# A change to a kernel

A Trainium2 kernel in raw Bass. Each change is traced through the code before it is run; then its result is given, and at the end why.

## The inputs

The reference program's inputs, by name, type and shape:

~~~text
x: float32 [6250, 96]
src: int32 [100000]
dst: int32 [100000]
edge_attr_32: float32 [100000, 32]
edge_weight: float32 [100000]
L0_gnn_mW1: float32 [128, 96]
L0_gnn_mb1: float32 [96]
L0_gnn_mW2: float32 [96, 96]
L0_gnn_mb2: float32 [96]
L0_gnn_gW1: float32 [128, 96]
L0_gnn_gb1: float32 [96]
L0_gnn_gW2: float32 [96, 1]
L0_gnn_gb2: float32 [1]
L0_gnn_uW1: float32 [192, 96]
L0_gnn_ub1: float32 [96]
L0_gnn_uW2: float32 [96, 96]
L0_gnn_ub2: float32 [96]
L0_gnn_ln_g: float32 [96]
L0_gnn_ln_b: float32 [96]
L1_gnn_W: float32 [96, 96]
L1_gnn_b: float32 [96]
~~~

## The kernel

This version passes the check below. Lines that stand in the diff are not repeated here, as marked.

~~~python
import concourse.bass as bass
from concourse import mybir
from contextlib import ExitStack
P = 128
N, E = 6250, 100000
ND, ED = 96, 32
TG = 8
GE = TG * P
TURNS = -(-E // (2 * GE))
NG = 2 * TURNS
NT = NG * TG
NB = -(-N // P)
NP = NB * P
W = 80
NW = -(-NP // W)
AW = NP + 2 * W
VC = ND + 2
HC = 2 * ND
LAG = 2
EPS = 1e-5
ROOT_SEED = float(0x5F3759DF)
assert ND + ED == P and NB == TURNS
def gnn_kernel(nc, t, out):
    fp32, i32, bf16 = mybir.dt.float32, mybir.dt.int32, mybir.dt.bfloat16
    ALU = mybir.AluOpType
    ACT = mybir.ActivationFunctionType
    AX = mybir.AxisListType.X
    ds = bass.ds
    x1s_table = nc.dram_tensor("x1s_table", [NP, ND], fp32, kind="Internal").ap()
    ctx = ExitStack()
    with ctx:
        def sb(name, shape, dt=fp32):
            return ctx.enter_context(nc.sbuf_tensor(name, shape, dt))
        def sem(name):
            return ctx.enter_context(nc.semaphore(name))
        ident = sb("ident", [P, P])
        before = sb("before", [P, NG])
        ones = sb("ones", [P, P])
        ones_b = sb("ones_b", [P, P], bf16)
        iota_w = sb("iota_w", [P, W])
        iota_i = sb("iota_i", [P, W], i32)
        win_i = sb("win_i", [P, NW], i32)
        win_off = sb("win_off", [P, NW])
        due_i = sb("due_i", [P, 1], i32)
        due = sb("due", [P, 1])
        pick_w = sb("pick_w", [P, 1])
        w1 = sb("w1", [P, HC])
        b1 = sb("b1", [3, 2, HC])
        b1_rest = sb("b1_rest", [3, 2, HC])
        b1_part = sb("b1_part", [3, 2, HC])
        b1_sum = sb("b1_sum", [3, 2, HC])
        b1_hi = sb("b1_hi", [3, 2, HC], bf16)
        b1_split = sb("b1_split", [P, 2, HC], bf16)
        gw2 = sb("gw2", [P, ND])
        gb2 = sb("gb2", [P, 1])
        half_gb2 = sb("half_gb2", [P, 1])
        mw2 = sb("mw2", [ND + 1, ND])
        uw1x = sb("uw1x", [ND + 1, ND])
        uw1a = sb("uw1a", [ND, ND])
        uw2 = sb("uw2", [ND + 1, ND])
        w_gcn = sb("w_gcn", [ND, ND])
        ln_g = sb("ln_g", [P, ND])
        ln_b = sb("ln_b", [P, ND])
        b_gcn = sb("b_gcn", [P, ND])
        dst_rows = sb("dst_rows", [NG, GE], i32)
        lo = sb("lo", [NG, 1])
        hi = sb("hi", [NG, 1])
        reach = sb("reach", [NG, 1])
        crossed = sb("crossed", [NG, NW])
        extra = sb("extra", [NG, 1])
        spread = sb("spread", [NG, 3 * NG + 1])
        lo_all = sb("lo_all", [P, NG])
        steer = sb("steer", [1, 3 * NG + 1], i32)
        dst_i = sb("dst_i", [P, NT], i32)
        dst_rel = sb("dst_rel", [P, NT])
        weight = sb("weight", [P, NT])
        x_t = sb("x_t", [ND + 1, NP])
        x_nat = sb("x_nat", [P, NB, ND])
        x1b = sb("x1b", [P, NB, ND])
        dinv = sb("dinv", [P, NB])
        acc1 = sb("acc1", [VC, AW])
        acc2 = sb("acc2", [ND, AW])
        idx = [sb(f"idx{u}", [P, TG], i32) for u in range(2)]
        rows = [sb(f"rows{u}", [P, TG, ND]) for u in range(2)]
        feat = [sb(f"feat{u}", [P, GE]) for u in range(2)]
        hid = [sb(f"hid{u}", [P, TG, HC]) for u in range(2)]
        vals = [sb(f"vals{u}", [P, TG, VC]) for u in range(2)]
        hot = [sb(f"hot{u}", [P, TG, W]) for u in range(2)]
        logit = [sb(f"logit{u}", [P, TG]) for u in range(2)]
        squash = [sb(f"squash{u}", [P, TG]) for u in range(2)]
        prod = sb("prod", [P, TG, ND])
        far_rel = sb("far_rel", [P, TG])
        far_hot = sb("far_hot", [P, TG, W])
        agg_t = sb("agg_t", [ND, P])
# ... lines 95 to 108 stand in the diff
        ps_xt = [psum(f"ps_xt{k}") for k in range(2)]
        ps_hid = [psum(f"ps_hid{k}") for k in range(2)]
        ps_win = [psum(f"ps_win{k}") for k in range(2)]
        ps_bt = psum("ps_bt")
# ... lines 113 to 118 stand in the diff
        s_fill = sem("s_fill")
        s_chain = sem("s_chain")
        s_spread = sem("s_spread")
        s_bcast = sem("s_bcast")
        s_steer = sem("s_steer")
        s_bias = sem("s_bias")
        s_idx = [sem(f"s_idx{u}") for u in range(2)]
        s_edge = [sem(f"s_edge{u}") for u in range(2)]
        s_rows = [sem(f"s_rows{u}") for u in range(2)]
        s_xt = sem("s_xt")
        s_feat = sem("s_feat")
        s_pre = sem("s_pre")
        s_gelu = sem("s_gelu")
        s_logit = sem("s_logit")
        s_squash = sem("s_squash")
        s_vals = sem("s_vals")
        s_win = sem("s_win")
        s_acc = sem("s_acc")
        s_far_hot = sem("s_far_hot")
        s_far_win = sem("s_far_win")
        s_wsum = sem("s_wsum")
        s_agg = sem("s_agg")
        s_aggc = sem("s_aggc")
        s_upre = sem("s_upre")
        s_ugelu = sem("s_ugelu")
        s_upd = sem("s_upd")
        s_updr = sem("s_updr")
        s_xs = sem("s_xs")
        s_xst = sem("s_xst")
        s_xstc = sem("s_xstc")
        s_xsw = sem("s_xsw")
        s_idx2 = [sem(f"s_idx2{u}") for u in range(2)]
        s_rows2 = [sem(f"s_rows2{u}") for u in range(2)]
        s_hot2 = sem("s_hot2")
        s_win2 = [sem(f"s_win2{u}") for u in range(2)]
        s_acc2 = sem("s_acc2")
        s_far_hot2 = sem("s_far_hot2")
        s_far_win2 = sem("s_far_win2")
        s_sum2 = sem("s_sum2")
        s_fin = sem("s_fin")
        s_finr = sem("s_finr")
        s_y = sem("s_y")
        s_out = sem("s_out")
        def at(eng, place):
            return place if isinstance(place, int) else eng.snap(place)
# ... lines 164 to 206 stand in the diff
        out_view = out.rearrange("(b p) c -> p b c", p=P)
        def flat(ap):
            return ap.rearrange("p a b -> p (a b)")
        WTS = [(w1[:, 0:ND], t["mW1"]), (w1[:, ND:HC], t["gW1"]),
               (b1[:, 0, 0:ND], t["mb1_3"]), (b1[:, 0, ND:HC], t["gb1_3"]),
               (b1[:, 1, 0:ND], t["mb1_3"]), (b1[:, 1, ND:HC], t["gb1_3"]),
               (gw2[:, :], t["gW2"]), (gb2[:, :], t["gb2"]),
               (mw2[0:ND, :], t["mW2"]), (mw2[ND:ND + 1, :], t["mb2"]),
               (uw1x[0:ND, :], t["uW1"][0:ND, :]), (uw1x[ND:ND + 1, :], t["ub1"]),
               (uw1a[:, :], t["uW1"][ND:HC, :]),
# ... lines 217 to 223 stand in the diff
            def load_idx(i, u):
                g = at(sp, 2 * i + u)
                wait(sp, s_xt, 2 * g - 2)
                sp.dma_start(idx[u][:, :], src_view[:, ds(g, 1), :].rearrange("p o c -> p (o c)")).then_inc(s_idx[u], 16)
            def load_edges(i, u):
# ... lines 229 to 235 stand in the diff
                load_edges(i, u)
            load_idx(0, 0)
# ... lines 238 to 270 stand in the diff
                pool.wait_ge(*known)
                pool.wait_ge(idx_sem[u], landed)
                for k in range(TG):
                    nc.gpsimd.indirect_dma_start(
                        out=place[u][:, k, :], out_offset=None, in_=table,
                        in_offset=bass.IndirectOffsetOnAxis(ap=idx[u][:, k:k + 1], axis=0)).then_inc(rows_sem[u], 16)
            def const(ins):
                ins.then_inc(s_const, 1)
                return 1
            n_const = 0
            gathers(16, 0, t["x_nat"], rows, s_idx, s_rows, (s_idx[0], 16))
            n_const += const(nc.gpsimd.memset(ident[:, :], 0.0))
            n_const += const(nc.gpsimd.memset(ones[:, :], 1.0))
            n_const += const(nc.gpsimd.memset(ones_b[:, :], 1.0))
            n_const += const(nc.gpsimd.iota(iota_i[:, :], [[1, W]], base=0, channel_multiplier=0))
            n_const += const(nc.gpsimd.iota(win_i[:, :], [[W, NW]], base=0, channel_multiplier=0))
            n_const += const(nc.gpsimd.iota(due_i[:, :], [[0, 1]], base=-P * (LAG - 1), channel_multiplier=P // 2))
            pool.wait_ge(s_const, n_const)
            n_const += const(nc.gpsimd.affine_select(out=ident[:, :], in_=ident[:, :], compare_op=ALU.not_equal, fill=1.0,
                                                     base=0, pattern=[[-1, P]], channel_multiplier=1))
            n_const += const(nc.gpsimd.affine_select(out=before[:, :], in_=ones[:, 0:NG], compare_op=ALU.is_gt, fill=0.0,
                                                     base=0, pattern=[[1, NG]], channel_multiplier=-1))
            n_const += const(nc.gpsimd.affine_select(out=pick_w[:, :], in_=ones[:, 0:1], compare_op=ALU.is_gt, fill=0.0,
                                                     base=-ND, pattern=[[0, 1]], channel_multiplier=1))
            assert n_const == N_CONST
            gathers(16, 1, t["x_nat"], rows, s_idx, s_rows, (s_idx[1], 16))
            with pool.Fori(32, 16 * TURNS + 1, 16) as landed:
                for u in range(2):
                    gathers(landed, u, t["x_nat"], rows, s_idx, s_rows, (s_idx[u], 16))
            pool.wait_ge(s_xsw, 16 * NB)
            with pool.Fori(16, 16 * TURNS + 1, 16) as landed:
                for u in range(2):
                    gathers(landed, u, x1s_table, rows, s_idx2, s_rows2, (s_xsw, 16 * NB))
        @block.tensor
        def _(pe):
# ... lines 306 to 320 stand in the diff
                    with pe.Fori(1, more + 1) as w:
                        pe.wait_ge(far_hot_sem, done + w)
                        for k in range(TG):
# ... lines 324 to 333 stand in the diff
                    if k % (TG // 2) == 0:
                        wait(pe, s_feat, 2 * g - 1 + k // (TG // 2))
# ... lines 336 to 343 stand in the diff
                    if j % 2 == 0:
                        pe.wait_ge(s_feat, 2 * g + j // 2 + 1)
                    wait(pe, s_gelu, 4 * g + j - 1)
                    nc.tensor.matmul(ps_hid[j % 2][:, 0:2 * HC], ones_b[:, :], flat(b1_split[:, :, :]), start=True, stop=False)
                    for q in range(2):
                        k = 2 * j + q
# ... lines 350 to 363 stand in the diff
                nc.tensor.matmul(ps_bt[0:ND, P:2 * P], uw1a[:, :], agg_t[:, :], start=False, stop=True).then_inc(s_upre, 1)
                wait(pe, s_updr, b)
                pe.wait_ge(s_wsum, b + 1)
                nc.tensor.matmul(ps_bn[:, ND:ND + 1], wsum[ND:VC, :], pick_w[ND:VC, :], start=True, stop=True)
# ... lines 368 to 394 stand in the diff
                    nc.scalar.activation(feat[u][0:ND, 4 * P * m:4 * P * (m + 1)], ps_xt[m][0:ND, :], ACT.Copy).then_inc(s_feat, 1)
                wait(act, s_vals, g - 1)
# ... lines 397 to 402 stand in the diff
                wait(act, s_upd, b)
                act.wait_ge(s_agg, b + 1)
                nc.scalar.activation(agg_t[:, :], ps_bt[0:ND, 0:P], ACT.Copy).then_inc(s_aggc, 1)
                nc.scalar.activation(wsum[ND:VC, :], acc1[ND:VC, ds(P * b, P)], ACT.Copy).then_inc(s_wsum, 1)
# ... lines 407 to 416 stand in the diff
                    act.wait_ge(s_acc2, NG)
                else:
# ... lines 419 to 432 stand in the diff
                ins.then_inc(s_chain, 1)
                dve.wait_ge(s_chain, chain[0])
            dve.wait_ge(s_win_in, 16)
            nc.vector.tensor_reduce(lo[:, :], dst_rows[:, :], AX, ALU.min)
            link(nc.vector.tensor_reduce(hi[:, :], dst_rows[:, :], AX, ALU.max))
            link(nc.vector.tensor_tensor(reach[:, :], hi[:, :], lo[:, :], ALU.subtract))
            dve.wait_ge(s_const, N_CONST)
            nc.vector.tensor_copy(iota_w[:, :], iota_i[:, :])
            nc.vector.tensor_copy(due[:, :], due_i[:, :])
            link(nc.vector.tensor_copy(win_off[:, :], win_i[:, :]))
            link(nc.vector.tensor_scalar(crossed[:, 1:NW], win_off[0:NG, 1:NW], reach[:, :], None, ALU.is_le))
# ... lines 444 to 450 stand in the diff
            link(nc.vector.tensor_copy(lo_all[:, :], ps_bn[:, 0:NG]))
            dve.wait_ge(s_dst, 32)
            link(nc.vector.tensor_tensor(dst_rel[:, :].rearrange("p (g k) -> p g k", k=TG),
# ... lines 454 to 461 stand in the diff
                link(nc.vector.tensor_scalar(b1_part[:, :, :], b1_hi[:, :, :], ident[0:3, k:k + 1], None, ALU.mult))
                if k == 0:
                    link(nc.vector.tensor_copy(b1_sum[:, :, :], b1_part[:, :, :]))
                else:
                    link(nc.vector.tensor_tensor(b1_sum[:, :, :], b1_sum[:, :, :], b1_part[:, :, :], ALU.add))
# ... lines 467 to 475 stand in the diff
                return nc.vector.tensor_tensor(
                    place[:, :, :], over_window(rel),
# ... lines 478 to 490 stand in the diff
                        nc.vector.drain()
                        nc.vector.tensor_scalar(far_rel[:, :], dst_rel[:, ds(TG * g, TG)], win_off[:, ds(w, 1)], None,
                                                ALU.subtract)
                        nc.vector.drain()
                        if weigh:
                            one_hot(far_hot, far_rel[:, :])
                            nc.vector.drain()
                            weigh_hot(far_hot, g).then_inc(far_hot_sem, 1)
                        else:
                            one_hot(far_hot, far_rel[:, :]).then_inc(far_hot_sem, 1)
                        dve.wait_ge(far_win_sem, done + w)
                        node = nc.s_assert_within(dve.snap(first_node + w * W), 0, AW - W)
# ... lines 503 to 511 stand in the diff
                nc.vector.tensor_scalar(r.bitcast(i32), s.bitcast(i32), -1.0, ROOT_SEED, ALU.mult, ALU.add)
                for _ in range(3):
                    nc.vector.drain()
                    nc.vector.scalar_tensor_tensor(s, r, -0.5, r, ALU.mult, ALU.mult)
                    nc.vector.drain()
                    nc.vector.tensor_tensor(s, s, v, ALU.mult)
# ... lines 518 to 603 stand in the diff
    import concourse.bacc as bacc
    from concourse import mybir as mb
    from concourse.bass_utils import run_bass_kernel_spmd
    a = {k.replace("L0_gnn_", "").replace("L1_gnn_", ""): np.asarray(v) for k, v in inputs.items()}
    EPAD = NT * P
    def by_tile(v, fill):
        full = np.full((EPAD,), fill, v.dtype)
        full[:E] = v
        return full.reshape(NT, P).T
    x = np.zeros((NP, ND), np.float32)
    x[:N] = a["x"]
    edge = np.zeros((EPAD, ED), np.float32)
    edge[:E] = a["edge_attr_32"]
    dst = np.full((EPAD,), N, np.int32)
# ... lines 618 to 624 stand in the diff
        "dst_rows": dst.reshape(NG, GE),
        "weight_t": by_tile(a["edge_weight"], 0),
        "edge_t": edge.T,
        "mW1": a["mW1"], "gW1": a["gW1"], "mb1_3": rep(a["mb1"], 3), "gb1_3": rep(a["gb1"], 3),
        "gW2": rep(a["gW2"]), "gb2": rep(a["gb2"]),
        "mW2": a["mW2"], "mb2": a["mb2"].reshape(1, ND),
        "uW1": a["uW1"], "ub1": a["ub1"].reshape(1, ND), "uW2": a["uW2"], "ub2": a["ub2"].reshape(1, ND),
        "W": a["W"], "ln_g": rep(a["ln_g"]), "ln_b": rep(a["ln_b"]), "b": rep(a["b"]),
    }
    arrays = {f"in_{k}": np.ascontiguousarray(v) for k, v in arrays.items()}
    nc = bacc.Bacc("TRN2", target_bir_lowering=False, num_devices=1)
    t = {k[3:]: nc.dram_tensor(k, v.shape, mb.dt.from_np(v.dtype), kind="ExternalInput").ap() for k, v in arrays.items()}
    out = nc.dram_tensor("out_nodes", (NP, ND), mb.dt.float32, kind="ExternalOutput").ap()
    gnn_kernel(nc, t, out)
    r = run_bass_kernel_spmd(nc, [arrays], core_ids=[0])
    return r.results[0]["out_nodes"][:N]
~~~

## The check

Each version is built for the chip and then run in the instruction-level simulator with its race detector on. The run must end, and the outputs must be finite and agree with the reference within bounds. A version can fail by a data race, a semaphore race, a deadlock, NaN or inf, wrong values, a read of memory that it has not written, or a refusal by the build. The simulator fills memory that was never written with NaN and refuses most reads of bytes that still belong to an earlier tile.

## Change 1, to the kernel above

~~~diff
--- before.py
+++ after.py
@@ -95,14 +95,16 @@
         upd_t = sb("upd_t", [ND + 1, P])
         wsum = sb("wsum", [P, P])
         h = sb("h", [P, ND])
-        x1 = sb("x1", [P, ND])
+        h_g = sb("h_g", [P, ND])
+        h2 = sb("h2", [P, ND])
+        h2_c = sb("h2_c", [P, ND])
         xs = sb("xs", [P, ND])
         y = sb("y", [P, ND])
-        stats = sb("stats", [P, 6])
-        mv = sb("mv", [P, 2])
-        rin = sb("rin", [P, 2])
-        root = sb("root", [P, 2])
-        step = sb("step", [P, 2])
+        stats = sb("stats", [P, 2, 6])
+        mv = sb("mv", [P, 2, 2])
+        rin = sb("rin", [P, 3])
+        root = sb("root", [P, 3])
+        step = sb("step", [P, 3])
         deg = sb("deg", [P, 1])
         def psum(name):
             return ctx.enter_context(nc.psum_tensor(name, [P, 512], fp32))
@@ -113,6 +115,7 @@
         ps_bn = psum("ps_bn")
         s_win_in = sem("s_win_in")
         s_dst = sem("s_dst")
+        s_w1 = sem("s_w1")
         s_wts = sem("s_wts")
         s_nodes = sem("s_nodes")
         s_const = sem("s_const")
@@ -164,43 +167,52 @@
         def wait(eng, s, count):
             if not isinstance(count, int) or count > 0:
                 eng.wait_ge(s, count)
-        def run_pass(eng, step_fn, block_a, block_b=None):
-            def turn(i, early):
-                step_fn(i, 0)
-                if early and block_b is not None and not (isinstance(i, int) and i < LAG + 1):
-                    block_b(i - LAG - 1)
-                step_fn(i, 1)
-                if early and not (isinstance(i, int) and i < LAG):
-                    block_a(i - LAG)
-            late = eng.value_load(steer[0:1, 3 * NG:3 * NG + 1], min_val=0, max_val=NG)
-            with eng.If(late < 1):
-                for i in range(LAG + 1):
+        def run_pass(eng, step_fn, block_a=None, block_b=None, lag_b=LAG + 1, after=None, close=None, finish=None):
+            def first_part(b):
+                if block_a is not None:
+                    block_a(b)
+            def second_part(b):
+                if block_b is not None:
+                    block_b(b)
+            def turn(i, easy):
+                step_fn(i, 0, easy)
+                if easy and not (isinstance(i, int) and i < lag_b):
+                    second_part(i - lag_b)
+                step_fn(i, 1, easy)
+                if easy and not (isinstance(i, int) and i < LAG):
+                    first_part(i - LAG)
+                if after is not None:
+                    after(i)
+            hard = eng.value_load(steer[0:1, 3 * NG:3 * NG + 1], min_val=0, max_val=NG * NW)
+            with eng.If(hard < 1):
+                for i in range(lag_b):
                     turn(i, True)
-                with eng.Fori(LAG + 1, TURNS) as i:
+                with eng.Fori(lag_b, TURNS) as i:
                     turn(i, True)
-                end_pass(eng, False)
-                if block_b is not None:
-                    block_b(TURNS - LAG - 1)
+                if close is not None:
+                    close(True)
+                for b in range(TURNS - lag_b, NB - LAG - 1):
+                    second_part(b)
                 for b in range(NB - LAG, NB):
-                    block_a(b)
-                    if block_b is not None:
-                        block_b(b)
+                    first_part(b)
+                    second_part(b - 1)
+                second_part(NB - 1)
+                if finish is not None:
+                    finish()
             with eng.Else():
                 turn(0, False)
                 with eng.Fori(1, TURNS) as i:
                     turn(i, False)
-                end_pass(eng, True)
-                block_a(0)
-                if block_b is not None:
-                    block_b(0)
-                with eng.Fori(1, NB) as b:
-                    block_a(b)
-                    if block_b is not None:
-                        block_b(b)
-        closing = {}
-        def end_pass(eng, all_late):
-            if eng in closing:
-                closing[eng]()
+                if close is not None:
+                    close(False)
+                if block_a is not None:
+                    first_part(0)
+                    with eng.Fori(1, NB) as b:
+                        first_part(b)
+                        second_part(b - 1)
+                    second_part(NB - 1)
+                    if finish is not None:
+                        finish()
         src_view = t["src_t"].rearrange("p (g c) -> p g c", g=NG)
         edge_view = t["edge_t"].rearrange("f (g c) -> f g c", g=NG)
         x1s_view = x1s_table.rearrange("(b p) c -> p b c", p=P)
@@ -217,7 +229,8 @@
                (uw2[0:ND, :], t["uW2"]), (uw2[ND:ND + 1, :], t["ub2"]),
                (w_gcn[:, :], t["W"]), (ln_g[:, :], t["ln_g"]), (ln_b[:, :], t["ln_b"]),
                (b_gcn[:, :], t["b"])]
-        WTS_LANDED = 16 * len(WTS)
+        N_W1 = 6
+        W1_LANDED, WTS_LANDED = 16 * N_W1, 16 * (len(WTS) - N_W1)
         block = ctx.enter_context(nc.Block())
         @block.sync
         def _(sp):
@@ -229,7 +242,7 @@
                 g = at(sp, 2 * i + u)
                 wait(sp, s_gelu, 4 * g - 4)
                 sp.dma_start(feat[u][ND:P, :], edge_view[:, ds(g, 1), :].rearrange("p o c -> p (o c)")).then_inc(s_edge[u], 16)
-            def load1(i, u):
+            def load1(i, u, easy):
                 if isinstance(i, int) and i == 0:
                     return
                 load_idx(i, u)
@@ -238,33 +251,22 @@
             load_idx(0, 1)
             sp.dma_start(dst_rows[:, :], t["dst_rows"]).then_inc(s_win_in, 16)
             load_edges(0, 0)
-            for dst, src in WTS[:6]:
-                sp.dma_start(dst, src).then_inc(s_wts, 16)
+            for dst, src in WTS[:N_W1]:
+                sp.dma_start(dst, src).then_inc(s_w1, 16)
             sp.dma_start(dst_i[:, :], t["dst_t"]).then_inc(s_dst, 16)
             sp.dma_start(weight[:, :], t["weight_t"]).then_inc(s_dst, 16)
-            for dst, src in WTS[6:]:
+            for dst, src in WTS[N_W1:]:
                 sp.dma_start(dst, src).then_inc(s_wts, 16)
             load_edges(0, 1)
-            sp.dma_start(x_t[0:ND, :], t["x_t"]).then_inc(s_nodes, 16)
+            sp.dma_start(x_t[:, :], t["x_t"]).then_inc(s_nodes, 16)
             sp.dma_start(x_nat[:, :, :], t["x_nat"].rearrange("(b p) c -> p b c", p=P)).then_inc(s_nodes, 16)
-            def store_x1s(b):
-                b = at(sp, b)
-                sp.wait_ge(s_xs, b + 1)
-                sp.dma_start(x1s_view[:, ds(b, 1), :], xs[:, :].rearrange("p (o c) -> p o c", o=1)).then_inc(s_xsw, 16)
-            def nothing(b):
-                pass
             sp.wait_ge(s_steer, 1)
-            run_pass(sp, load1, nothing, store_x1s)
-            def load2(i, u):
+            run_pass(sp, load1)
+            def load2(i, u, easy):
                 g = at(sp, 2 * i + u)
                 wait(sp, s_win2[u], i)
                 sp.dma_start(idx[u][:, :], src_view[:, ds(g, 1), :].rearrange("p o c -> p (o c)")).then_inc(s_idx2[u], 16)
-            def store_out(b):
-                b = at(sp, b)
-                sp.wait_ge(s_y, b + 1)
-                sp.dma_start(out_view[:, ds(b, 1), :], y[:, :].rearrange("p (o c) -> p o c", o=1)).then_inc(s_out, 16)
-            run_pass(sp, load2, nothing, store_out)
-            sp.wait_ge(s_out, 16 * NB)
+            run_pass(sp, load2)
         @block.gpsimd
         def _(pool):
             def gathers(landed, u, table, place, idx_sem, rows_sem, known):
@@ -306,15 +308,17 @@
             pe.wait_ge(s_const, N_CONST)
             pe.wait_ge(s_spread, 1)
             nc.tensor.matmul(ps_bn[:, 0:3 * NG + 1], ones[0:NG, :], spread[:, :], start=True, stop=True).then_inc(s_bcast, 1)
-            pe.wait_ge(s_wts, WTS_LANDED)
+            pe.wait_ge(s_w1, W1_LANDED)
             pe.wait_ge(s_bias, 1)
             pe.wait_ge(s_steer, 1)
-            def window(g, u, count, lhs, rws, acc_sem, win_sem, far_hot_sem, far_win_sem):
+            def window(g, u, easy, lhs, rws, acc_sem, win_sem, far_hot_sem, far_win_sem):
                 wait(pe, acc_sem, g - 1)
                 for k in range(TG):
                     mm = nc.tensor.matmul(ps_win[u][0:rws, 0:W], lhs[u][:, k, :], hot[u][:, k, :],
                                           start=(k == 0), stop=(k == TG - 1))
                 mm.then_inc(win_sem, 1)
+                if easy:
+                    return
                 more = pe.value_load(steer[0:1, ds(NG + g, 1)], min_val=0, max_val=NW - 1)
                 with pe.If(more > 0):
                     done = pe.value_load(steer[0:1, ds(2 * NG + g, 1)], min_val=0, max_val=NW * NG)
@@ -324,10 +328,10 @@
                             mm = nc.tensor.matmul(ps_win[u][0:rws, 0:W], lhs[u][:, k, :], far_hot[:, k, :],
                                                   start=(k == 0), stop=(k == TG - 1))
                         mm.then_inc(far_win_sem, 1)
-            def window1(g, u):
+            def window1(g, u, easy):
                 pe.wait_ge(s_vals, g + 1)
-                window(g, u, None, vals, VC, s_acc, s_win, s_far_hot, s_far_win)
-            def step1(i, u):
+                window(g, u, easy, vals, VC, s_acc, s_win, s_far_hot, s_far_win)
+            def step1(i, u, easy):
                 g = 2 * i + u
                 pe.wait_ge(s_rows[u], 16 * TG * (i + 1))
                 for k in range(TG):
@@ -336,8 +340,6 @@
                     mm = nc.tensor.transpose(ps_xt[k // 4][0:ND, P * (k % 4):P * (k % 4 + 1)], rows[u][:, k, :], ident[:, :])
                     if k % 4 == 3:
                         mm.then_inc(s_xt, 1)
-                if not (isinstance(g, int) and g == 0):
-                    window1(g - 1, 1 - u)
                 for j in range(TG // 2):
                     if j == 0:
                         pe.wait_ge(s_edge[u], 16 * (i + 1))
@@ -350,14 +352,19 @@
                         mm = nc.tensor.matmul(ps_hid[j % 2][:, HC * q:HC * (q + 1)], feat[u][:, P * k:P * (k + 1)], w1[:, :],
                                               start=False, stop=(q == 1))
                     mm.then_inc(s_pre, 1)
-            def close1():
-                window1(NG - 1, 1)
+                if not (isinstance(g, int) and g == 0):
+                    window1(g - 1, 1 - u, easy)
+            def close1(easy):
+                window1(NG - 1, 1, easy)
             def block1a(b):
                 if isinstance(b, int) and b >= NB - LAG:
                     pe.wait_ge(s_acc, NG)
                 else:
                     pe.wait_ge(s_acc, 2 * b + 2 * LAG)
-                wait(pe, s_xstc, b)
+                if isinstance(b, int) and b == 0:
+                    pe.wait_ge(s_wts, WTS_LANDED)
+                    pe.wait_ge(s_nodes, 32)
+                    pe.wait_ge(s_fill, 1)
                 nc.tensor.matmul(ps_bt[0:ND, 0:P], mw2[:, :], acc1[0:ND + 1, ds(P * b, P)], start=True, stop=True).then_inc(s_agg, 1)
                 pe.wait_ge(s_aggc, b + 1)
                 nc.tensor.matmul(ps_bt[0:ND, P:2 * P], uw1x[:, :], x_t[:, ds(P * b, P)], start=True, stop=False)
@@ -368,27 +375,24 @@
                 pe.wait_ge(s_ugelu, b + 1)
                 nc.tensor.matmul(ps_bn[:, 0:ND], upd_t[:, :], uw2[:, :], start=True, stop=True).then_inc(s_upd, 1)
             def block1b(b):
+                wait(pe, s_xstc, b)
                 pe.wait_ge(s_xs, b + 1)
                 nc.tensor.transpose(ps_bt[0:ND, 2 * P:3 * P], xs[:, :], ident[:, :]).then_inc(s_xst, 1)
-            pe.wait_ge(s_nodes, 32)
-            pe.wait_ge(s_fill, 1)
-            closing[pe] = close1
-            run_pass(pe, step1, block1a, block1b)
-            def step2(i, u):
+            run_pass(pe, step1, block1a, block1b, LAG + 2, close=close1)
+            def step2(i, u, easy):
                 g = 2 * i + u
                 pe.wait_ge(s_rows2[u], 16 * TG * (i + 1))
                 pe.wait_ge(s_hot2, g + 1)
-                window(g, u, None, rows, ND, s_acc2, s_win2[u], s_far_hot2, s_far_win2)
+                window(g, u, easy, rows, ND, s_acc2, s_win2[u], s_far_hot2, s_far_win2)
             def block2(b):
                 pe.wait_ge(s_sum2, b + 1)
                 wait(pe, s_finr, b)
                 nc.tensor.matmul(ps_bn[:, 0:ND], agg_t[:, :], w_gcn[:, :], start=True, stop=True).then_inc(s_fin, 1)
-            del closing[pe]
             run_pass(pe, step2, block2)
         @block.scalar
         def _(act):
             act.wait_ge(s_steer, 1)
-            def step1(i, u):
+            def step1(i, u, easy):
                 g = 2 * i + u
                 for m in range(2):
                     act.wait_ge(s_xt, 2 * g + m + 1)
@@ -397,6 +401,11 @@
                 for j in range(TG // 2):
                     act.wait_ge(s_pre, 4 * g + j + 1)
                     nc.scalar.activation(flat(hid[u][:, 2 * j:2 * j + 2, :]), ps_hid[j % 2][:, 0:2 * HC], ACT.Gelu).then_inc(s_gelu, 1)
+                if u == 0:
+                    squash1(g, u)
+            def after1(i):
+                squash1(2 * i + 1, 1)
+            def squash1(g, u):
                 act.wait_ge(s_logit, g + 1)
                 nc.scalar.activation(squash[u][:, :], logit[u][:, :], ACT.Tanh, bias=half_gb2[:, :], scale=0.5).then_inc(s_squash, 1)
             def block1a(b):
@@ -407,10 +416,13 @@
                 act.wait_ge(s_upre, b + 1)
                 nc.scalar.activation(upd_t[0:ND, :], ps_bt[0:ND, P:2 * P], ACT.Gelu).then_inc(s_ugelu, 1)
             def block1b(b):
+                b = at(act, b)
+                act.wait_ge(s_xs, b + 1)
+                act.dma_start(x1s_view[:, ds(b, 1), :], xs[:, :].rearrange("p (o c) -> p o c", o=1)).then_inc(s_xsw, 16)
                 act.wait_ge(s_xst, b + 1)
                 nc.scalar.activation(acc2[:, ds(P * b, P)], ps_bt[0:ND, 2 * P:3 * P], ACT.Copy).then_inc(s_xstc, 1)
-            run_pass(act, step1, block1a, block1b)
-            def step2(i, u):
+            run_pass(act, step1, block1a, block1b, LAG + 2, after=after1)
+            def step2(i, u, easy):
                 pass
             def block2(b):
                 if isinstance(b, int) and b >= NB - LAG:
@@ -419,14 +431,18 @@
                     act.wait_ge(s_acc2, 2 * b + 2 * LAG)
                 wait(act, s_fin, b)
                 nc.scalar.activation(agg_t[:, :], acc2[:, ds(P * b, P)], ACT.Copy).then_inc(s_sum2, 1)
-            run_pass(act, step2, block2)
+            def block2b(b):
+                b = at(act, b)
+                act.wait_ge(s_y, b + 1)
+                act.dma_start(out_view[:, ds(b, 1), :], y[:, :].rearrange("p (o c) -> p o c", o=1)).then_inc(s_out, 16)
+            run_pass(act, step2, block2, block2b)
+            act.wait_ge(s_out, 16 * NB)
         @block.vector
         def _(dve):
-            nc.vector.memset(acc1[:, :], 0.0)
+            nc.vector.memset(b1_split[:, :, :], 0.0)
             nc.vector.memset(acc2[:, NP:AW], 0.0)
-            nc.vector.memset(b1_split[:, :, :], 0.0)
-            nc.vector.memset(upd_t[ND:ND + 1, :], 1.0)
-            nc.vector.memset(x_t[ND:ND + 1, :], 1.0).then_inc(s_fill, 1)
+            nc.vector.memset(rin[:, :], 1.0)
+            nc.vector.memset(upd_t[ND:ND + 1, :], 1.0).then_inc(s_fill, 1)
             chain = [0]
             def link(ins):
                 chain[0] += 1
@@ -444,7 +460,8 @@
             link(nc.vector.tensor_reduce(extra[:, :], crossed[:, 1:NW], AX, ALU.add))
             nc.vector.tensor_scalar(spread[:, 0:NG], ident[0:NG, 0:NG], lo[:, :], None, ALU.mult)
             nc.vector.tensor_scalar(spread[:, NG:2 * NG], ident[0:NG, 0:NG], extra[:, :], None, ALU.mult)
-            nc.vector.tensor_tensor(spread[:, 3 * NG:3 * NG + 1], lo[:, :], due[0:NG, :], ALU.is_lt)
+            nc.vector.scalar_tensor_tensor(spread[:, 3 * NG:3 * NG + 1], lo[:, :], due[0:NG, :], extra[:, :],
+                                           ALU.is_lt, ALU.add)
             nc.vector.tensor_scalar(spread[:, 2 * NG:3 * NG], before[0:NG, :], extra[:, :], None, ALU.mult).then_inc(s_spread, 1)
             dve.wait_ge(s_bcast, 1)
             nc.vector.tensor_copy(steer[0:1, :], ps_bn[0:1, 0:3 * NG + 1])
@@ -454,8 +471,7 @@
                                          dst_i[:, :].rearrange("p (g k) -> p g k", k=TG),
                                          lo_all[:, :].rearrange("p (g o) -> p g o", o=1).to_broadcast([P, NG, TG]),
                                          ALU.subtract))
-            dve.wait_ge(s_wts, WTS_LANDED)
-            nc.vector.tensor_scalar(half_gb2[:, :], gb2[:, :], 0.5, None, ALU.mult)
+            dve.wait_ge(s_w1, W1_LANDED)
             rest = b1
             for k in range(3):
                 link(nc.vector.tensor_copy(b1_hi[:, :, :], rest[:, :, :]))
@@ -467,9 +483,11 @@
                 link(nc.vector.tensor_tensor(b1_rest[:, :, :], rest[:, :, :], b1_hi[:, :, :], ALU.subtract))
                 rest = b1_rest
             link(nc.vector.tensor_copy(b1_split[0:3, :, :], b1_sum[:, :, :]))
-            nc.vector.tensor_copy(step[:, 0:1], half_gb2[:, :]).then_inc(s_bias, 1)
-            nc.vector.tensor_copy(step[:, 1:2], half_gb2[:, :]).then_inc(s_steer, 1)
-            dve.wait_ge(s_nodes, 32)
+            nc.vector.memset(step[:, 0:1], 0.0).then_inc(s_bias, 1)
+            dve.wait_ge(s_wts, WTS_LANDED)
+            link(nc.vector.tensor_scalar(half_gb2[:, :], gb2[:, :], 0.5, None, ALU.mult))
+            nc.vector.memset(step[:, 1:2], 0.0).then_inc(s_steer, 1)
+            nc.vector.memset(acc1[:, :], 0.0)
             def over_window(ap):
                 return ap.rearrange("p (k o) -> p k o", o=1).to_broadcast([P, TG, W])
             def one_hot(place, rel):
@@ -478,13 +496,16 @@
                     iota_w[:, :].rearrange("p (o w) -> p o w", o=1).to_broadcast([P, TG, W]), ALU.is_equal)
             def weigh_hot(place, g):
                 return nc.vector.tensor_tensor(place[:, :, :], place[:, :, :], over_window(weight[:, ds(TG * g, TG)]), ALU.mult)
-            def take_window(acc, rws, g, u, win_sem, win_count, acc_sem, far_hot_sem, far_win_sem, weigh):
+            def take_window(acc, rws, g, u, easy, win_sem, win_count, acc_sem, far_hot_sem, far_win_sem, weigh):
                 first_node = dve.value_load(steer[0:1, ds(g, 1)], min_val=0, max_val=NP - 1)
+                nc.vector.drain()
+                dve.wait_ge(win_sem, win_count)
+                added = nc.vector.tensor_tensor(acc[0:rws, ds(first_node, W)], acc[0:rws, ds(first_node, W)],
+                                                ps_win[u][0:rws, 0:W], ALU.add)
+                if easy:
+                    added.then_inc(acc_sem, 1)
+                    return
                 more = dve.value_load(steer[0:1, ds(NG + g, 1)], min_val=0, max_val=NW - 1)
-                nc.vector.drain()
-                dve.wait_ge(win_sem, win_count)
-                nc.vector.tensor_tensor(acc[0:rws, ds(first_node, W)], acc[0:rws, ds(first_node, W)],
-                                        ps_win[u][0:rws, 0:W], ALU.add)
                 with dve.If(more > 0):
                     done = dve.value_load(steer[0:1, ds(2 * NG + g, 1)], min_val=0, max_val=NW * NG)
                     with dve.Fori(1, more + 1) as w:
@@ -503,9 +524,9 @@
                         nc.vector.tensor_tensor(acc[0:rws, ds(node, W)], acc[0:rws, ds(node, W)],
                                                 ps_win[u][0:rws, 0:W], ALU.add)
                 nc.vector.drain()
-                nc.vector.tensor_copy(step[:, 0:1], half_gb2[:, :]).then_inc(acc_sem, 1)
-            def rsqrt(n):
-                v, r, s = rin[:, 0:n], root[:, 0:n], step[:, 0:n]
+                nc.vector.memset(far_rel[:, 0:1], 0.0).then_inc(acc_sem, 1)
+            def rsqrt(a, z):
+                v, r, s = rin[:, a:z], root[:, a:z], step[:, a:z]
                 nc.vector.drain()
                 nc.vector.tensor_scalar(s.bitcast(i32), v.bitcast(i32), 1, None, ALU.logical_shift_right)
                 nc.vector.drain()
@@ -518,86 +539,95 @@
                     nc.vector.drain()
                     nc.vector.scalar_tensor_tensor(r, s, 1.5, r, ALU.add, ALU.mult)
                 nc.vector.drain()
-            def moments(src):
-                nc.vector.drain()
-                nc.vector.bn_stats(stats[:, :], src[:, :])
-                nc.vector.drain()
-                nc.vector.bn_aggr(mv[:, :], stats[:, :])
-                nc.vector.drain()
-                nc.vector.tensor_scalar(rin[:, 0:1], mv[:, 1:2], EPS, None, ALU.add)
-            def normed(dst, src):
-                return nc.vector.tensor_scalar(dst, src, mv[:, 0:1], root[:, 0:1], ALU.subtract, ALU.mult)
-            def step1(i, u):
+            def step1(i, u, easy):
                 g = 2 * i + u
                 one_hot(hot[u], dst_rel[:, ds(TG * g, TG)])
                 nc.vector.tensor_copy(vals[u][:, :, ND + 1:VC], weight[:, ds(TG * g, TG)].rearrange("p (k o) -> p k o", o=1))
-                if not (isinstance(g, int) and g == 0):
-                    take_window(acc1, VC, g - 1, 1 - u, s_win, g, s_acc, s_far_hot, s_far_win, False)
                 dve.wait_ge(s_gelu, 4 * g + 4)
                 nc.vector.tensor_tensor(prod[:, :, :], hid[u][:, :, ND:HC],
                                         gw2[:, :].rearrange("p (o c) -> p o c", o=1).to_broadcast([P, TG, ND]), ALU.mult)
                 nc.vector.drain()
                 nc.vector.tensor_reduce(logit[u][:, :], prod[:, :, :], AX, ALU.add).then_inc(s_logit, 1)
+                if not (isinstance(g, int) and g == 0):
+                    take_window(acc1, VC, g - 1, 1 - u, easy, s_win, g, s_acc, s_far_hot, s_far_win, False)
                 dve.wait_ge(s_squash, g + 1)
                 nc.vector.tensor_scalar(vals[u][:, :, ND:ND + 1], squash[u][:, :].rearrange("p (k o) -> p k o", o=1),
                                         0.5, 0.5, ALU.mult, ALU.add)
                 nc.vector.drain()
                 nc.vector.tensor_tensor(vals[u][:, :, 0:ND], hid[u][:, :, 0:ND],
                                         vals[u][:, :, ND:ND + 1].to_broadcast([P, TG, ND]), ALU.mult).then_inc(s_vals, 1)
-            def close1():
-                take_window(acc1, VC, NG - 1, 1, s_win, NG, s_acc, s_far_hot, s_far_win, False)
+            def close1(easy):
+                take_window(acc1, VC, NG - 1, 1, easy, s_win, NG, s_acc, s_far_hot, s_far_win, False)
+            def block1(b, first, second):
+                here, last = ds(b, 1), ds(b - 1, 1)
+                row = lambda a, where: a[:, where, :].rearrange("p o c -> p (o c)")
+                nc.vector.drain()
+                if second:
+                    nc.vector.bn_stats(stats[:, 1, :], h2[:, :])
+                if first:
+                    if isinstance(b, int) and b == 0:
+                        dve.wait_ge(s_nodes, 32)
+                    dve.wait_ge(s_upd, b + 1)
+                    nc.vector.tensor_tensor(h[:, :], row(x_nat, here), ps_bn[:, 0:ND], ALU.add)
+                    nc.vector.tensor_scalar(deg[:, :], ps_bn[:, ND:ND + 1], 1.0, 0.0, ALU.add, ALU.is_gt)
+                    nc.vector.tensor_scalar(rin[:, 2:3], ps_bn[:, ND:ND + 1], 1.0, 1e-30, ALU.add, ALU.max).then_inc(s_updr, 1)
+                    nc.vector.tensor_tensor(row(x1b, here), row(x_nat, here), ln_b[:, :], ALU.add)
+                    nc.vector.drain()
+                    nc.vector.bn_stats(stats[:, 0, :], h[:, :])
+                nc.vector.drain()
+                if first:
+                    nc.vector.bn_aggr(mv[:, 0, :], stats[:, 0, :])
+                if second:
+                    nc.vector.bn_aggr(mv[:, 1, :], stats[:, 1, :])
+                nc.vector.drain()
+                lo_col, hi_col = (0 if first else 1), (2 if second else 1)
+                nc.vector.tensor_scalar(rin[:, lo_col:hi_col].rearrange("p (k o) -> p k o", o=1),
+                                        mv[:, lo_col:hi_col, 1:2], EPS, None, ALU.add)
+                if first:
+                    nc.vector.scalar_tensor_tensor(h_g[:, :], h[:, :], mv[:, 0, 0:1], ln_g[:, :], ALU.subtract, ALU.mult)
+                if second:
+                    nc.vector.tensor_scalar(h2_c[:, :], h2[:, :], mv[:, 1, 0:1], None, ALU.subtract)
+                rsqrt(lo_col, 3 if first else 2)
+                if second:
+                    wait(dve, s_xst, b - 1)
+                    wait(dve, s_xsw, 16 * b - 16)
+                    nc.vector.tensor_scalar(xs[:, :], h2_c[:, :], root[:, 1:2], dinv[:, last], ALU.mult,
+                                            ALU.mult).then_inc(s_xs, 1)
+                    nc.vector.scalar_tensor_tensor(row(x1b, last), h2_c[:, :], root[:, 1:2], b_gcn[:, :], ALU.mult, ALU.add)
+                if first:
+                    nc.vector.tensor_tensor(dinv[:, here], root[:, 2:3], deg[:, :], ALU.mult)
+                    nc.vector.scalar_tensor_tensor(h2[:, :], h_g[:, :], root[:, 0:1], row(x1b, here), ALU.mult, ALU.add)
             def block1a(b):
-                here = ds(b, 1)
-                xb = x_nat[:, here, :].rearrange("p o c -> p (o c)")
-                nc.vector.drain()
-                dve.wait_ge(s_upd, b + 1)
-                nc.vector.tensor_tensor(h[:, :], xb, ps_bn[:, 0:ND], ALU.add)
-                nc.vector.tensor_scalar(deg[:, :], ps_bn[:, ND:ND + 1], 1.0, 0.0, ALU.add, ALU.is_gt)
-                nc.vector.tensor_scalar(rin[:, 1:2], ps_bn[:, ND:ND + 1], 1.0, 1e-30, ALU.add, ALU.max).then_inc(s_updr, 1)
-                moments(h)
-                rsqrt(2)
-                nc.vector.tensor_tensor(dinv[:, here], root[:, 1:2], deg[:, :], ALU.mult)
-                normed(h[:, :], h[:, :])
-                nc.vector.drain()
-                nc.vector.tensor_tensor(h[:, :], h[:, :], ln_g[:, :], ALU.mult)
-                nc.vector.drain()
-                nc.vector.tensor_tensor(h[:, :], h[:, :], ln_b[:, :], ALU.add)
-                nc.vector.drain()
-                nc.vector.tensor_tensor(h[:, :], h[:, :], xb, ALU.add)
-                moments(h)
-                rsqrt(1)
-                normed(x1[:, :], h[:, :])
-                nc.vector.drain()
-                wait(dve, s_xst, b)
-                wait(dve, s_xsw, 16 * b)
-                nc.vector.tensor_scalar(xs[:, :], x1[:, :], dinv[:, here], None, ALU.mult).then_inc(s_xs, 1)
-                nc.vector.tensor_tensor(x1b[:, here, :].rearrange("p o c -> p (o c)"), x1[:, :], b_gcn[:, :], ALU.add)
-            def nothing(b):
-                pass
-            closing[dve] = close1
-            run_pass(dve, step1, block1a, nothing)
+                block1(b, True, not (isinstance(b, int) and b == 0))
+            def finish1():
+                block1(NB, False, True)
+            run_pass(dve, step1, block1a, close=close1, finish=finish1)
             dve.wait_ge(s_xstc, NB)
-            def step2(i, u):
+            def step2(i, u, easy):
                 g = 2 * i + u
                 one_hot(hot[u], dst_rel[:, ds(TG * g, TG)])
                 nc.vector.drain()
                 weigh_hot(hot[u], g).then_inc(s_hot2, 1)
                 if not (isinstance(g, int) and g == 0):
-                    take_window(acc2, ND, g - 1, 1 - u, s_win2[1 - u], i + u, s_acc2, s_far_hot2, s_far_win2, True)
-            def close2():
-                take_window(acc2, ND, NG - 1, 1, s_win2[1], TURNS, s_acc2, s_far_hot2, s_far_win2, True)
+                    take_window(acc2, ND, g - 1, 1 - u, easy, s_win2[1 - u], i + u, s_acc2, s_far_hot2, s_far_win2, True)
+            def close2(easy):
+                take_window(acc2, ND, NG - 1, 1, easy, s_win2[1], TURNS, s_acc2, s_far_hot2, s_far_win2, True)
             def block2(b):
                 here = ds(b, 1)
                 nc.vector.drain()
                 dve.wait_ge(s_fin, b + 1)
                 nc.vector.scalar_tensor_tensor(h[:, :], ps_bn[:, 0:ND], dinv[:, here], x1b[:, here, :].rearrange("p o c -> p (o c)"),
                                                ALU.mult, ALU.add).then_inc(s_finr, 1)
-                moments(h)
-                rsqrt(1)
+                nc.vector.drain()
+                nc.vector.bn_stats(stats[:, 0, :], h[:, :])
+                nc.vector.drain()
+                nc.vector.bn_aggr(mv[:, 0, :], stats[:, 0, :])
+                nc.vector.drain()
+                nc.vector.tensor_scalar(rin[:, 0:1], mv[:, 0, 1:2], EPS, None, ALU.add)
+                rsqrt(0, 1)
                 wait(dve, s_out, 16 * b)
-                normed(y[:, :], h[:, :]).then_inc(s_y, 1)
-            closing[dve] = close2
-            run_pass(dve, step2, block2)
+                nc.vector.tensor_scalar(y[:, :], h[:, :], mv[:, 0, 0:1], root[:, 0:1], ALU.subtract, ALU.mult).then_inc(s_y, 1)
+            run_pass(dve, step2, block2, close=close2)
 N_CONST = 9
 def kernel(**inputs):
     import numpy as np
@@ -618,7 +648,7 @@
     dst[:E] = a["dst"]
     rep = lambda v, n=P: np.broadcast_to(v.reshape(1, -1), (n, v.size))
     arrays = {
-        "x_t": x.T,
+        "x_t": np.concatenate([x.T, np.ones((1, NP), np.float32)]),
         "x_nat": x,
         "src_t": by_tile(a["src"].astype(np.int32), 0),
         "dst_t": by_tile(a["dst"].astype(np.int32), N),
~~~

### Trace

1. Hunks in order.
- Tiles: `x1` is replaced by `h_g`, `h2`, `h2_c`; `stats` and `mv` gain a slot; `rin`, `root`, `step` become [P, 3].
- Semaphore `s_w1` is added.
- `run_pass`: parameters `lag_b`, `after`, `close`, `finish`; an `easy` flag; `second_part` trails `first_part`.
- `WTS` is split 6 / rest.
- SP: both store blocks are gone; `x_t` is loaded with its row of ones; `run_pass(sp, load1)` is followed directly by `run_pass(sp, load2)`.
- PE: the window follows the hidden matmuls; `s_xstc` wait moves from `block1a` to `block1b`; `s_wts`, `s_nodes`, `s_fill` waits move to block 0.
- ACT: `squash1` is split off, u=1 goes in `after1`; stores of `xs` and `y` are issued here.
- DVE: setup is reordered, `spread` column 3*NG also adds `extra`, `take_window` gets an easy form, `block1` is fused with a lag, `block2` is inlined.
- Host: `x_t` gets the ones row.

2. Constants. NB = ceil(6250/128) = 49, TURNS = ceil(100000/2048) = 49, NG = 98. The assert holds. `lag_b` is 4 on PE and ACT for pass 1 and 3 elsewhere. SBUF growth is a few hundred floats per partition, small.

3. Setup. The first six `WTS` entries are two of `w1` and four of `b1`, so `s_w1` >= 96 covers the bias split and PE's `w1`. `half_gb2` and `gw2` follow `s_wts`. `acc1` is cleared after `s_steer`, but on DVE before any `take_window`, whose `nc.vector.drain()` separates them. `rin` is filled with 1.0. The ones row of `x_t` is awaited by `pe.wait_ge(s_nodes, 32)` at block 0. These close. The new `scalar_tensor_tensor` gives (lo < due) + extra; all operands are SBUF from partition 0, and `extra` was linked. A zero sum implies no extra window, so `easy` may skip the far loop.

4. Can the new step order deadlock? DVE g: one-hot, wait `s_gelu` 4g+4, logit, window g-1 (`s_win` g), wait `s_squash` g+1. PE issues window g-1 after hidden g, needing `s_vals` g, incremented by DVE in step g-1. For u=1, ACT runs `block1a(i-2)` before squash 2i+1. PE's `block1a(i-2)` needs `s_acc` 2i, made by DVE in step(i,0), and `s_updr` i-2, made in turn i-1. No cycle.

5. Fused block. At turn i DVE runs `block1(i-2)`, making `s_xs` reach i-2. PE and ACT at turn i+1 call `block1b(i-3)`, waiting `s_xs` >= i-2: met. DVE waits `s_xst` and `s_xsw` for b-1 completions, from `block1b(b-2)` = `block1b(i-4)` in turn i: met. Tail on PE: `range(45, 46)` gives 45; then first 47, second 46, first 48, second 47, second 48. DVE runs 47, 48, then `finish1`. `block1(48)` needs `s_xst` 47, that is block 46, present before first 48. No stall.

6. Fused arithmetic. `h_g` = (h - mean) * ln_g, x1b = x + ln_b, h2 = h_g * root + x1b, which is norm plus residual. For b-1, `h2_c` * root * dinv is `xs`, and `h2_c` * root + b_gcn replaces x1b. Dependent steps have drains between them. At b=0, `lo_col:hi_col` is 0:1 and `rin` column 1 still holds 1.0. Values agree.

7. Removed wait in PE `block1a`. `ps_bt` holds the aggregation (columns 0:P) and the transpose (2P:3P) in one bank. In the tail PE issues `block1b(46)`, the transpose with `s_xst`, then `block1a(48)`, whose only wait before its matmul is `pe.wait_ge(s_acc, NG)`. Is ACT's copy `acc2[...] <- ps_bt[0:ND, 2 * P:3 * P]` ordered before that matmul? `s_xstc` was that order, and now it is awaited only in the next `block1b`. `s_acc` 98 was already required at block 47 and comes from DVE without ACT's copy 46. In steady turns step(i,1)'s `s_gelu` waits lie between; in the tail nothing does. PE writes and ACT reads one bank in the same quadrants. The Trainium skill's PSUM page says such pairs collide whatever the columns. This is a first unordered pair, late in pass 1; the hard path has it too.

8. SP without the store blocks. Previously `store_x1s(b)` waited `s_xs` up to 49 before pass 2's loads, so all pass-1 gathers had been consumed before `load2` wrote `idx`. What orders it now? For the last turn, `load_idx(48, 0)`: g = 96, wait `s_xt` >= 190 (transposes of g <= 94), write `idx[0]`. `load_edges`: `wait(sp, s_gelu, 4 * g - 4)` = 380 (gelus of g <= 94). Then g = 97: `s_xt` >= 192 (g <= 95), write `idx[1]`; `s_gelu` >= 384 (g <= 95).

9. Next on SP is `load2(0, 0)`: `wait(sp, s_win2[u], i)` with i = 0 emits nothing, and `sp.dma_start(idx[u][:, :], ...)` writes `idx[0]`. The latest facts known to SP are that tiles g <= 95 were transposed and passed through gelu. Gather 96 reads `idx[0]` after `s_idx[0]` >= 784, and its completion is visible through `s_rows[0]`, then `s_xt` 193 onwards. SP waits on none of these.

10. Could an indirect order close it? `s_gelu` 384 comes from ACT after hidden matmuls of g = 95, which need rows of 95. The pool queue issues turn 48's gathers after turn 47's, but issue and completion of gather 96 are not implied by rows 95 landing. The index load of 96 itself is also not awaited by SP before its second write to the same bytes. The DMA page says two DMAs, even on one queue, are not ordered without the completion semaphore. `load2(0, 1)` on `idx[1]` is worse: gather 97 and its index load are equally unawaited. In the `Else` branch `turn(0, False)` also has static i = 0, so both branches have it. Hidden lines in `load_edges` are just its opening; the waits quoted are in the hunks.

11. Other places. Pass-2 gathers wait `s_xsw` 784, so at the pass boundary `x1s_table` and `rows` are safe. The `y` store on ACT waits `s_y`; DVE waits `s_out` 16b before rewriting it. Those hold.

12. Weighing. The riskiest change is the pass boundary on SP: the write of `idx[0]` and `idx[1]` for pass 2 is unordered with the last pass-1 gathers and index loads, on every path. The `ps_bt` bank conflict in the tail is second. Both are accesses that nothing orders, so a race report is the expected first failure, ahead of any wrong values from overwritten indices.

Verdict before the run: it fails with a data race (chance of passing: 4 in 100).

### Result

The version failed with a data race.

~~~text
RaceCondition: Single-core race (core 0)
WRITE(idx0) without proper synchronization with prior op READ(idx0) that updates s_rows0 to 6160, but this WRITE only waited on s_rows0 >= 6144. The current op is SDMA packets on HWDGE queue of SP (qSPDynamicHW) engines 0,1,2,3,4,5,6,7,8,9,10,11,12,13,14,15 (#220 on engine 0).
Prior Instruction I-358 :  PL DMACopy out=[dt.float32@rows0_set:[[768, 128], [1, 96]]] in=[dt.float32@in_x_nat_set:[[96, 6272], [1, 96]], dt.int32@idx0_set:[[8, 128], [1, 1]], R[Pool_last_index_356]] queue=qPoolDynamic mode=Copy oob_is_err=True cce_op=AluOpType.bypass single_packet=False ant_dge_precooked=False  update:S[s_rows0]+=16
Current Instruction I-223 :  SP DMACopy out=[dt.int32@idx0_set:[[8, 128], [1, 8]]] in=[dt.int32@in_src_t_set:[[784, 128], [1, 8]]] queue=qSPDynamicHW mode=Copy oob_is_err=True cce_op=AluOpType.bypass single_packet=False ant_dge_precooked=True  update:S[s_idx20]+=16
~~~

## Trying a fix

Step 9 found this: the WRITE of `idx0` is `load2(0, 0)`, knowing `s_rows0` 6144 (48 turns of 128); the READ is turn 48's first gather, 6160. SP needs `s_xt` at `2 * NG`, covering both buffers. Step 7's dropped `s_xstc` wait returns as `b - 1`.

~~~diff
--- before.py
+++ after.py
@@ -267,4 +267,5 @@
                 wait(sp, s_win2[u], i)
                 sp.dma_start(idx[u][:, :], src_view[:, ds(g, 1), :].rearrange("p o c -> p (o c)")).then_inc(s_idx2[u], 16)
+            sp.wait_ge(s_xt, 2 * NG)
             run_pass(sp, load2)
         @block.gpsimd
@@ -366,4 +367,5 @@
                     pe.wait_ge(s_nodes, 32)
                     pe.wait_ge(s_fill, 1)
+                wait(pe, s_xstc, b - 1)
                 nc.tensor.matmul(ps_bt[0:ND, 0:P], mw2[:, :], acc1[0:ND + 1, ds(P * b, P)], start=True, stop=True).then_inc(s_agg, 1)
                 pe.wait_ge(s_aggc, b + 1)
~~~

The last transposes raise `s_xt` to 196 only after all gathers of turn 48 landed, and those followed their index loads, so pass 2 may overwrite both `idx` buffers. Before `block1a(b)` PE has issued `block1b` up to `b - 2` in the steady turns, the tail and the `Else` branch, so `b - 1` copies always arrive and neither wait can stall. The risk left is a fault in the fused block that the early stop hid. Chance of passing: 85 in 100.

The patched version passed the check.

The run confirms that both hunks together pass the check, not on a chip. The patch cures the fault; the returned `s_xstc` wait was never tested alone. The wait asks for more than `idx[0]` needs: PE waits for all eight gathers of group 96 before its first transpose of that group, so `s_xt` at 193 would do for `idx[0]`. Another place to mend is the `Else` branch: there `block1a(48)` on PE has a runtime `b` and waits for `s_acc` at 100, while `s_acc` ends at 98. Change 1 left that wait as it was, and no message shows it.

## Why change 1 failed

The load of `idx[0]` runs on the SP queue and the gather on the Pool queue, and two queues do not order each other's DMAs; a wait that follows the first DMA's completion semaphore orders the second: the rule comes from the DMA page and the code. Before the change the store's wait `sp.wait_ge(s_xs, b + 1)` stood between the passes. A chip can be harmed: a late gather would take the indices of group 0 or 1 and fetch wrong rows (not run). The `ps_bt` collision, by the PSUM page, is a separate fault that no message shows.

The trace in hindsight. Steps 8 to 10 decided it: 190, 192, 380 and 384 recount correctly. One remark in step 10 is false, on a point that does not bear on the verdict: it says that `load_edges` has hidden lines, but its `def` line stands in the kernel and its three body lines stand in the diff, so nothing of it is unprinted. The result settles the `idx[0]` doubt. It leaves the `idx[1]` case and the `ps_bt` collision of step 7 unreported; the patched version has neither, since it waits for `s_xt` 196 and for `s_xstc` b - 1. Step 7 looks at block 48, and block 47 in the tail is exposed in the same way by the transpose of block 45.

To carry over. When work is moved off a queue, list the waits that leave with it and recheck each later access on that queue that relied on one of them, such as the first load of the next pass, where a wait with count 0 emits nothing.
